# A change to a kernel

A Trainium2 kernel in raw Bass. Each change is traced through the code before it is run; then its result is given, and at the end why.

## The inputs

From the reference program:

~~~python
kernel_name = 'mk_xattn_ffn_d1_seqx_r4_4fec20'
~~~

The reference program's inputs, by name, type and shape:

~~~text
x: float32 [2, 1024, 256]
ctx_1024: float32 [2, 64, 256]
mask_BxS2_bk0: bool [2, 64]
L0_xattn_ln_x_w: float32 [256]
L0_xattn_ln_x_b: float32 [256]
L0_xattn_ln_l_w: float32 [256]
L0_xattn_ln_l_b: float32 [256]
L0_xattn_Wq: float32 [256, 512]
L0_xattn_Wkv: float32 [256, 1024]
L0_xattn_q_scale: float32 [64]
L0_xattn_k_scale: float32 [64]
L0_xattn_Wo: float32 [512, 256]
L0_xattn_ln_o_w: float32 [256]
L0_xattn_ln_o_b: float32 [256]
L0_ffn_router_w: float32 [256, 16]
L0_ffn_expert_bias: float32 [16]
L0_ffn_shared_w1: float32 [1, 256, 1024]
L0_ffn_shared_w2: float32 [1, 256, 1024]
L0_ffn_shared_w3: float32 [1, 1024, 256]
L0_ffn_routed_w1: float32 [16, 256, 256]
L0_ffn_routed_w2: float32 [16, 256, 256]
L0_ffn_routed_w3: float32 [16, 256, 256]
~~~

## The kernel

This version passes the check below. Parts that the changes do not touch are left out, as marked.

~~~python
from contextlib import ExitStack
import concourse.bass as bass
from concourse import mybir
F32 = mybir.dt.float32
F32R = mybir.dt.float32r
I32 = mybir.dt.int32
ACT = mybir.ActivationFunctionType
ALU = mybir.AluOpType
AX = mybir.AxisListType
B, S, D = 2, 1024, 256
M = 64
H, DH = 8, 64
INNER = H * DH
P = 128
DK = D // P
TQ = S // P
TK = TQ + 1
NT = B * TQ
BH = B * H
QC = 512
CH = S // QC
SCALE = 8.0
LN_EPS, L2_EPS = 1e-5, 1e-12
MASKED = -1e30
E, HID = 16, 256
SH = 1024
SU = SH // P
GR = 512
RCOL = 32
RT = P // RCOL
RR = TQ // RT
NG = NT * P // GR
TOP = 2
NS = (TOP * NT * P + E * (P - 1)) // P
NGAT = 3
FAR = 99.0
PAIRS = B * H // 2
NCH = PAIRS * CH
BATCH = 3
PHASES = TK // BATCH
RING = 3
# ... lines 42 to 48 stand in the diff
    eng.wait_ge(sem, value)
def build(nc, x, ctx, mask, ln_x_w, ln_x_b, ln_l_w, ln_l_b, wq, wkv, q_scale, k_scale, wo,
          ln_o_w, ln_o_b, router_w, expert_bias, sw1, sw2, sw3, rw1, rw2, rw3, out, dbg=None):
    es = ExitStack()
    def sb(name, shape, dt=F32, stack=es):
        return stack.enter_context(nc.sbuf_tensor(name, shape, dt))
    def sem(name):
# ... lines 56 to 61 stand in the diff
    zero = sb("zero", [P, 1])
    zrow = sb("zrow", [P, D])
    lnw = sb("lnw", [P, 2, 2, DK])
    qks = sb("qks", [P, 2])
    maskf = sb("maskf", [P, B])
    mask_i = sb("mask_i", [M, B], I32)
    maskrow_i = sb("maskrow_i", [P, B, M], I32)
    wr = sb("wr", [P, DK, RCOL])
    ebias = sb("ebias", [P, E])
    exps = sb("exps", [P, NS + 1], I32)
    posi = sb("posi", [P, NT, TOP], I32)
    gate = sb("gate", [P, NT, TOP])
    st = sb("st", [P, 2, 6])
    mv = sb("mv", [P, 2, 2])
    sd = sb("sd", [P, 2, 1])
    rs = sb("rs", [P, 2, 1])
    first = ExitStack()
    wqkv = sb("wqkv", [P, DK, 3 * INNER], stack=first)
    xin = sb("xin", [P, 2, D], stack=first)
    xn = sb("xn", [P, 2, D], stack=first)
    xn2 = sb("xn2", [P, 2, D], stack=first)
    xT = sb("xT", [P, 2, DK, P], stack=first)
    sq = sb("sq", [P, 2, INNER], stack=first)
    ssq = sb("ssq", [P, 2 * H], stack=first)
    nrm = sb("nrm", [P, 2 * H], stack=first)
    rnr = sb("rnr", [P, 2 * H], stack=first)
    first_end = nc.sbuf_bytes_remaining
    first.close()
# ... lines 90 to 95 left out
    gat = [sb(f"slot_result{i}", [P, TOP, D], stack=moe) for i in range(NGAT)]
    moe.close()
    early = ExitStack()
    prob = sb("prob", [P, PROBS, 2, QC], stack=early)
    early.enter_context(nc.sbuf_tensor("rest_of_first", [P, (nc.sbuf_bytes_remaining - first_end) // 4], F32))
    att = ExitStack()
    on = sb("on", [P, TQ, B, INNER], stack=att)
    kn = sb("kn", [P, TK, B, INNER], stack=att)
    vn = sb("vn", [P, TK, B, INNER], stack=att)
    k_hi, k_lo, q_hi, q_lo = [], [], [], []
    for i in range(2):
        k_hi.append(sb(f"k_hi{i}", [P, TK * P], F32R, att))
        k_lo.append(sb(f"k_lo{i}", [P, TK * P], F32R, att))
        q_hi.append(sb(f"q_hi{i}", [P, S], F32R, att))
        q_lo.append(sb(f"q_lo{i}", [P, S], F32R, att))
# ... lines 111 to 122 stand in the diff
    att_end = nc.sbuf_bytes_remaining
    att.close()
    ffn = ExitStack()
    w3r = sb("w3r", [P, E, HID // P, D], stack=ffn)
    x2 = sb("x2", [P, NT, D], stack=ffn)
    xf = sb("xf", [P, NT, D], stack=ffn)
    xfT = sb("xfT", [P, DK, NT * P], stack=ffn)
    w12r = sb("w12r", [P, E, DK, 2 * HID], stack=ffn)
# ... lines 131 to 137 stand in the diff
    W12_AT = 4 * (B * H * TQ * DH + 3 * NT * D)
    CST_AT = 4 * (TQ + 2 * TK) * B * INNER
    rt.enter_context(nc.sbuf_tensor("below_consts", [P, CST_AT // 4], F32))
    below_bytes = nc.sbuf_bytes_remaining
    wo_sb = sb("wo_sb", [P, INNER // P, D], stack=rt)
    lno = sb("lno", [P, 2, D], stack=rt)
    xres = sb("xres", [P, 2, 2, D], stack=rt)
    yn = sb("yn", [P, 2, D], stack=rt)
    cst_bytes = below_bytes - nc.sbuf_bytes_remaining
    onehot = [sb(f"onehot{k}", [P, NT, E], stack=rt) for k in range(TOP)]
    logits = sb("logits", [P, RR, B * P], stack=rt)
    score = sb("score", [P, NT, E], stack=rt)
    sel = sb("sel", [P, NT, E], stack=rt)
    work = [sb(f"work{k}", [P, NT, E], stack=rt) for k in range(2)]
    best = sb("best", [P, NT], stack=rt)
# ... lines 153 to 166 left out
    rt_bytes = below_bytes - nc.sbuf_bytes_remaining
    PER_E = 4 * DK * 2 * HID
    OVER_C = (CST_AT - W12_AT) // PER_E
    OVER_R = (CST_AT + cst_bytes - W12_AT) // PER_E
    OVER_END = -(-(CST_AT + rt_bytes - W12_AT) // PER_E)
    rt.close()
    early.close()
    bank = [es.enter_context(nc.psum_tensor(f"bank{i}", [P, 512], F32)) for i in range(8)]
    ident_made, ln_loaded, w_loaded = sem("ident_made"), sem("ln_weights_loaded"), sem("projections_loaded")
    consts_loaded, consts_made, masks_made = sem("consts_loaded"), sem("consts_made"), sem("masks_made")
    xs_zeroed = sem("xs_zeroed")
    x_loaded, x_used, var_ready, rs_ready = sem("x_loaded"), sem("x_used"), sem("var_ready"), sem("rs_ready")
    xnorm_ready, xt_turned, xT_ready = sem("xnorm_ready"), sem("xt_turned"), sem("xT_ready")
    q_made, k_made, v_made = sem("q_made"), sem("k_made"), sem("v_made")
    sq_ready, ssq_ready, nrm_ready = sem("sq_ready"), sem("ssq_ready"), sem("nrm_ready")
    q_used, k_used, v_used = sem("q_used"), sem("k_used"), sem("v_used")
    ring_made, ring_used, hi_ready = sem("ring_made"), sem("ring_used"), sem("hi_ready")
# ... lines 184 to 189 stand in the diff
    xf_ready, xf_turned, xf_moved = sem("xf_ready"), sem("xf_turned"), sem("xf_moved")
    logits_made, logits_ready, logits_turned = sem("logits_made"), sem("logits_ready"), sem("logits_turned")
    d_consts, score_ready, taken_ready, counts_made, routed = (sem("d_consts"), sem("score_ready"),
                                                              sem("taken_ready"), sem("counts_made"), sem("routed"))
    placed, gates_ready, scattered = sem("placed"), sem("gates_ready"), sem("scattered")
    w12s_loaded, w3s_loaded, wr_loaded = sem("w12s_loaded"), sem("w3s_loaded"), sem("routed_weights_loaded")
    hid_made, sil_ready, hid_ready, ysh_made, ysh_added = (sem("hid_made"), sem("sil_ready"), sem("hid_ready"),
                                                         sem("ysh_made"), sem("ysh_added"))
    slot_loaded = [sem(f"slot_loaded{i}") for i in range(4)]
    slot_turned, slotT_ready, w_placed, rh_made = (sem("slot_turned"), sem("slotT_ready"), sem("w_placed"),
                                                   sem("rh_made"))
    rsil_ready, rg_ready, ry_made, yo_ready = sem("rsil_ready"), sem("rg_ready"), sem("ry_made"), sem("yo_ready")
    yo_stored = [sem(f"yo_stored{i}") for i in range(2)]
    gathered = [sem(f"gathered{i}") for i in range(NGAT)]
    combined, out_stored = sem("combined"), sem("out_stored")
# ... lines 205 to 222 left out
    TURN_AT = {0: (0, 1), 1: (2, 3, 4)}
    K_LEFT, K_RIGHT, Q_LEFT, Q_RIGHT, K_CTX = range(TURNS)
    ring_at, ring_order = {}, []
    def ring_put(*key):
        ring_at[key] = len(ring_order)
        ring_order.append(key)
    def ring_rounds(i, numbers):
        for r in numbers:
            if r is not None:
                ring_put("piece", i, r, 0)
                ring_put("piece", i, r, 1)
    for g in range(TURNS):
        ring_put("turn", 0, g)
    ring_rounds(0, range(NROUND))
    for i in range(PAIRS):
        ring_put("neg", i)
        for f in range(CH * PHASES):
            if i + 1 < PAIRS:
                for g in TURN_AT.get(f, ()):
                    ring_put("turn", i + 1, g)
                ring_rounds(i + 1, ROUNDS.get(f, ()))
            if f == PHASES:
                ring_put("sum", 2 * i)
# ... lines 246 to 251 stand in the diff
    LOW, HIGH = slice(0, DH), slice(DH, P)
    GB = NG - 1
    FIRST = 2
    EARLY = FIRST
    COUNT_AT = 15
    def beside(n):
        t = FIRST + n // 2
        return t if n >= 0 and n % 2 == 0 and t < TQ else None
    def cbanks(t, late=False):
        i = 4 if t == 0 else 2 if t == EARLY and not late else 6
        return bank[i], bank[i + 1]
    block = es.enter_context(nc.Block())
    @block.sync
    def _(sp):
        c = consts_loaded
        def load_x(t, kind):
            wait(sp, x_used, t)
            for b in range(B):
                if kind == "latent":
# ... lines 271 to 277 left out
            sp.dma_start(wqkv[:, k, INNER:], wkv[k * P:(k + 1) * P, :]).then_inc(w_loaded, 16)
        for r in range(2):
            sp.dma_start(qks[r * DH:(r + 1) * DH, 0:1], q_scale.rearrange("(p a) -> p a", a=1)).then_inc(c, 16)
            sp.dma_start(qks[r * DH:(r + 1) * DH, 1:2], k_scale.rearrange("(p a) -> p a", a=1)).then_inc(c, 16)
        for b in range(B):
            sp.dma_start(mask_i[:, b:b + 1], mask[b, :].rearrange("(m a) -> m a", a=1)).then_inc(c, 16)
        for r in (0, DH):
            sp.dma_start(maskrow_i[r:r + 1, :, :], mask.rearrange("(a b) m -> a b m", a=1)).then_inc(c, 16)
        sp.dma_start(ebias[:, :], expert_bias.rearrange("(a d) -> a d", a=1).to_broadcast([P, E])).then_inc(c, 16)
        sp.dma_start(wr[:, :, 0:E], router_w.rearrange("(k p) e -> p k e", p=P)).then_inc(c, 16)
        with sp.Fori(1, TQ) as t:
            load_x(t, "latent")
        load_x(TQ, "context")
        sp.wait_ge(masks_made, 1)
        for s in range(NS):
# ... lines 293 to 298 stand in the diff
        sp.dma_start(lno[:, 1, :], ln_o_b.rearrange("(a d) -> a d", a=1).to_broadcast([P, D])).then_inc(c_loaded, 16)
        def load_res(t):
            wait(sp, xres_used, t - 1)
            for b in range(B):
# ... lines 303 to 308 stand in the diff
            load_res(t)
        def load_w12(e):
            sp.dma_start(w12r[:, e, :, 0:HID], rw1[e].rearrange("(k p) h -> p k h", p=P)).then_inc(wr_loaded, 16)
            sp.dma_start(w12r[:, e, :, HID:], rw2[e].rearrange("(k p) h -> p k h", p=P)).then_inc(wr_loaded, 16)
        with sp.Fori(0, OVER_C) as e:
            load_w12(e)
        with sp.Fori(OVER_END, E) as e:
            load_w12(e)
        sp.wait_ge(y_made, TQ)
        with sp.Fori(0, E) as e:
            sp.dma_start(w3r[:, e, :, :], rw3[e].rearrange("(k p) d -> p k d", p=P)).then_inc(wr_loaded, 16)
        sp.wait_ge(xf_ready, TQ)
        for e in range(OVER_C, OVER_R):
            load_w12(e)
        sp.wait_ge(gates_ready, 1)
# ... lines 324 to 326 left out
        def slot(s, i, c):
            if inside(s + 3):
                wait(sp, slot_turned, s)
# ... lines 330 to 345 left out
    def _(pool):
        g = nc.gpsimd
        g.memset(half[:, :, :], -0.5)
        g.memset(eps[:, :, :], LN_EPS)
        g.memset(ident[:, :], 0.0)
        g.memset(wr[:, :, E:], 0.0)
        g.drain()
        g.affine_select(out=ident[:, :], in_=ident[:, :], compare_op=ALU.not_equal, fill=1.0,
                        base=0, pattern=[[-1, P]], channel_multiplier=1)
        g.drain().then_inc(ident_made, 1)
        def deviations(made, count, ready):
            pool.wait_ge(made, count)
            g.tensor_tensor(sd[:, :, :], mv[:, :, 1:2], eps[:, :, :], ALU.add)
            g.drain()
            g.tensor_tensor(rs[:, :, :], sd[:, :, :], half[:, :, :], ALU.pow).then_inc(ready, 1)
# ... lines 361 to 367 stand in the diff
        g.memset(maskrow[:, :, :].bitcast(F32), 0.0)
        g.drain()
        def stage_a(t):
            deviations(var_ready, 2 * t + 3, rs_ready)
            if not (isinstance(t, int) and t == TQ - 1):
                deviations(var_ready, 2 * t + 4, rs_ready)
        stage_a(0)
        pool.wait_ge(consts_loaded, 16 * NC_CONST)
        g.tensor_scalar(maskf[0:M, :], mask_i[:, :], -1.0, -MASKED, ALU.add, ALU.mult)
        for r in (0, DH):
            g.drain()
            g.tensor_scalar(maskrow[r:r + 1, :, :], maskrow_i[r:r + 1, :, :], -1.0, -MASKED, ALU.add, ALU.mult)
            g.drain()
            g.memset(firstrow[r:r + 1, :].bitcast(F32), 1.0)
            g.drain()
        g.tensor_scalar(qks[:, 0:1], qks[:, 0:1], SCALE, None, ALU.mult)
        for r in (0, DH):
            g.affine_select(out=own_tile[:, :], in_=own_tile[:, :], compare_op=ALU.not_equal, fill=1.0,
                            base=-r, pattern=[[-1, TQ]], channel_multiplier=1)
            g.drain()
        g.drain().then_inc(masks_made, 1)
        with pool.Fori(1, TQ - 1) as t:
            stage_a(t)
# ... lines 391 to 397 stand in the diff
            for kt in range(2, ADDS):
                pool.wait_ge(probs_ready, 2 * (n + kt + 1))
                pool.wait_ge(summed, ADDS * m + kt - 1)
                g.tensor_tensor(acc[:, m % 2, :, :], acc[:, m % 2, :, :], prob[:, (n + kt) % PROBS, :, :],
                                ALU.add).then_inc(summed, 1)
            pool.wait_ge(tail_ready, m + 1)
            pool.wait_ge(summed, ADDS * (m + 1) - 1)
            g.tensor_tensor(acc[:, m % 2, :, :], acc[:, m % 2, :, :], tail[:, :, :], ALU.add).then_inc(summed, 1)
        pool.wait_ge(o_ready, NCH)
        g.memset(upper[:, :], 1.0)
        g.memset(allones[:, :], 1.0)
        g.iota(number_i[:, :], pattern=[[1, E]], base=-int(FAR), channel_multiplier=0)
        g.iota(slot_i[:, :], pattern=[[1, NS + 1]], base=0, channel_multiplier=0)
        g.drain()
        g.tensor_copy(number[:, :], number_i[:, :])
# ... lines 413 to 417 left out
        def add_bias(t):
            pool.wait_ge(xres_loaded[t % 2], 32 * (t // 2 + 1))
            g.tensor_tensor(xres[:, t % 2, :, :], xres[:, t % 2, :, :], lno[:, 1, :].unsqueeze(1).to_broadcast([P, 2, D]),
                            ALU.add).then_inc(xres_ready, 1)
# ... lines 422 to 436 left out
        for n in range(NT):
            wait(pool, combined, n - NGAT + 1)
# ... lines 439 to 443 left out
    def _(pe):
        mm_ = nc.tensor.matmul
        pe.wait_ge(ident_made, 1)
        def turn_x(t):
            pe.wait_ge(xnorm_ready, t + 1)
            for c in range(B):
                for k in range(DK):
                    last = nc.tensor.transpose(bank[c][:, k * P:(k + 1) * P], xn2[:, c, k * P:(k + 1) * P], ident[:, :])
                last.then_inc(xt_turned, 1)
        def project(n, c, j):
            made, used = ((q_made, q_used), (k_made, k_used), (v_made, v_used))[j]
            pe.wait_ge(xT_ready, n + 1)
            wait(pe, used, n - 1)
            for k in range(DK):
                last = mm_(bank[2 + 3 * c + j][:, :], xT[:, c, k, :], wqkv[:, k, j * INNER:(j + 1) * INNER],
# ... lines 459 to 461 left out
        def stage_a(t):
            for j in range(3):
                project(2 * t, 0, j)
            for j in range(2):
                project(2 * t + 1, 1, j)
            turn_x(t + 1)
            project(2 * t + 1, 1, 2)
        pe.wait_ge(w_loaded, 16 * 2 * DK)
        pair_loop(pe, stage_a, TQ)
        for c in range(B):
            for j in (1, 2):
                project(NT + c, c, j)
        pe.wait_ge(q_used, NT)
        pe.wait_ge(k_used, NT + B)
        pe.wait_ge(v_used, NT + B)
# ... lines 477 to 483 stand in the diff
            cols = slice(j * P, (j + 1) * P)
            src, first, n = {K_LEFT: (kn, 0, 4), K_RIGHT: (kn, 4, 4), K_CTX: (kn, TQ, 1),
                             Q_LEFT: (on, 0, 4), Q_RIGHT: (on, 4, 4)}[g]
            dst = ring_slot("turn", i, g)
            for a in range(n):
                last = nc.tensor.transpose(dst[:, a * P:(a + 1) * P], src[:, first + a, b, cols], ident[:, :])
            last.then_inc(ring_made, 1)
        def piece_round(i, r):
            p, b = i % 2, i // (PAIRS // B)
            two = [ring_slot("piece", i, r, h) for h in range(2)]
# ... lines 494 to 507 stand in the diff
                        start=True, stop=False, skip_group_check=True)
                for t in range(TQ):
                    for h, rows in enumerate((LOW, HIGH)):
                        last = mm_(two[h][:, t * M:(t + 1) * M], q_hi[p][rows, t * P:(t + 1) * P],
                                   k_hi[p][rows, S:S + M], start=False, stop=(t == TQ - 1), skip_group_check=True)
                        if t == TQ - 1:
                            last.then_inc(ring_made, 1)
        def turn_neg(i):
            dst = ring_slot("neg", i)
            pe.wait_ge(neg_ready, i + 1)
            nc.tensor.transpose(dst[:, 0:P], zneg[:, :, :].rearrange("p a d -> p (a d)"), ident[:, :])\
                .then_inc(ring_made, 1)
        def score_slot(i, s):
            p = i % 2
            c, kt = divmod(s, TK)
            n = SLOTS * i + s
            keys, queries = slice(kt * P, (kt + 1) * P), slice(c * QC, (c + 1) * QC)
# ... lines 525 to 531 stand in the diff
                        stop=False)
# ... lines 533 to 539 stand in the diff
        def weigh(n):
            m, kt = divmod(n, TK)
            i = m // CH
# ... lines 543 to 549 stand in the diff
            last.then_inc(pv_done, 1)
        def total(m):
# ... lines 552 to 558 stand in the diff
        for r in range(NROUND):
            piece_round(0, r)
        def stage_b(i):
            more = i + 1 < PAIRS
            turn_neg(i)
            for f in range(CH * PHASES):
                rounds = ROUNDS.get(f, (None,) * 4) if more else (None,) * 4
                if more:
                    for g in TURN_AT.get(f, ()):
                        turn_heads(i + 1, g)
                if rounds[0] is not None:
                    piece_round(i + 1, rounds[0])
                for a in range(BATCH):
                    score_slot(i, BATCH * f + a)
                    if rounds[a + 1] is not None:
                        piece_round(i + 1, rounds[a + 1])
                for a in range(BATCH):
                    n = SLOTS * i + BATCH * (f - 1) + a
                    if n >= 0:
                        weigh(n)
                if f == PHASES:
# ... lines 580 to 582 left out
        for i in range(PAIRS):
            stage_b(i)
        for a in range(BATCH):
            weigh(SLOTS * PAIRS - BATCH + a)
        total(NCH - 1)
        pe.wait_ge(o_ready, NCH)
        pe.wait_ge(c_loaded, 48)
        def project_o(t):
# ... lines 591 to 594 left out
            for c in range(B):
                for j in range(4):
                    last = mm_(cbanks(t)[0][:, c * D:(c + 1) * D], on[:, t, c, j * P:(j + 1) * P], wo_sb[:, j, :],
# ... lines 598 to 608 left out
        def route(r):
            pe.wait_ge(xf_moved, RT * (r + 1))
            pe.wait_ge(y_used, RT * (r + 1))
            for k in range(DK):
                for i in range(RT):
                    t = RT * r + i
                    last = mm_(bank[6][i * RCOL:(i + 1) * RCOL, 0:B * P], wr[:, k, :],
                               xfT[:, k, 2 * t * P:(2 * t + 2) * P], start=(k == 0), stop=(k == DK - 1))
            last.then_inc(logits_made, 1)
        def turn_logits():
            pe.wait_ge(logits_ready, RR)
            for r in range(RR):
                for c in range(B):
                    j = B * r + c
                    last = nc.tensor.transpose(bank[6][:, j * P:(j + 1) * P], logits[:, r, c * P:(c + 1) * P],
# ... lines 624 to 629 left out
        def count_tokens():
# ... lines 631 to 633 left out
            mm_(bank[6][:, 0:E], upper[:, :], taken[:, :], start=True, stop=True)
            mm_(bank[7][:, 0:E], allones[:, :], taken[:, :], start=True, stop=True).then_inc(counts_made, 1)
        def hidden(g, u):
            n = SU * g + u
            wait(pe, hid_ready, n - 1)
            for w in range(2):
                for k in range(DK):
                    last = mm_(bank[2 * (u % 2) + w][:, :], w12s[:, k, w, u * P:(u + 1) * P],
                               xfT[:, k, bass.ds(g * GR, GR)], start=(k == 0), stop=(k == DK - 1))
            last.then_inc(hid_made, 1)
        def down(g, u, beside_pair=None):
            pe.wait_ge(hid_ready, SU * g + u + 1)
            if u == 0:
                wait(pe, ysh_added, g)
                pe.wait_ge(w3s_loaded, 16)
            for j in range(4):
                if j == 2 and beside_pair is not None:
                    turn_xf(beside_pair)
                last = mm_(bank[4 + j // 2][:, (j % 2) * D:(j % 2 + 1) * D], gsh[:, u % 2, j * P:(j + 1) * P],
# ... lines 653 to 681 left out
        def turn_slot(s, i, c):
            pe.wait_ge(slot_loaded[c % 4], 16 * (i + c // 4 + 1))
            for k in range(DK):
                last = nc.tensor.transpose(bank[c % 2][:, k * P:(k + 1) * P], xsl[:, c % 4, k * P:(k + 1) * P],
                                           ident[:, :])
            last.then_inc(slot_turned, 1)
        def slot_hidden(s, p):
            pe.wait_ge(slotT_ready, s + 1)
            pe.wait_ge(w_placed, s + 1)
            wait(pe, rg_ready, s - 1)
            for j in range(2 * HID // P):
                for k in range(DK):
                    last = mm_(bank[2 + p][:, j * P:(j + 1) * P], w_slot[:, p, k, j * P:(j + 1) * P], xsT[:, p, k, :],
                               start=(k == 0), stop=(k == DK - 1))
            last.then_inc(rh_made, 1)
        def slot_down(s, p):
            e = nc.tensor.value_load(exps[0:1, bass.ds(s, 1)], min_val=0, max_val=E - 1)
            pe.wait_ge(rg_ready, s + 1)
            wait(pe, yo_ready, s - 1)
            for k in range(HID // P):
                last = mm_(bank[6 + p][:, 0:D], rgT[:, p, k * P:(k + 1) * P], w3r[:, e, k, :],
# ... lines 703 to 716 left out
    def _(act):
        a = nc.scalar.activation
        for kind, vecs in enumerate(((ln_l_w, ln_l_b), (ln_x_w, ln_x_b))):
            for i, vec in enumerate(vecs):
                for k in range(DK):
                    act.dma_start(lnw[:, kind, i, k:k + 1],
                                  vec[k * P:(k + 1) * P].rearrange("(p a) -> p a", a=1)).then_inc(ln_loaded, 16)
        def affine(n, c, kind):
            act.wait_ge(xt_turned, n + 1)
            wait(act, v_made, n - 1)
            for k in range(DK):
                last = a(xT[:, c, k, :], bank[c][:, k * P:(k + 1) * P], ACT.Identity,
                         scale=lnw[:, kind, 0, k:k + 1], bias=lnw[:, kind, 1, k:k + 1])
            last.then_inc(xT_ready, 1)
        def square(n, c, i):
            wait(act, ssq_ready, n)
            act.wait_ge((q_made, k_made)[i], n + 1)
            a(sq[:, i, :], bank[2 + 3 * c + i][:, :], ACT.Square).then_inc(sq_ready, 1)
        def keep_v(t, n, c):
            act.wait_ge(v_made, n + 1)
            a(vn[:, t, c, :], bank[4 + 3 * c][:, :], ACT.Copy).then_inc(v_used, 1)
# ... lines 738 to 763 left out
        def round_heads(i, g):
            p = i % 2
            u = ring_at[("turn", i, g)]
            act.wait_ge(ring_made, u + 1)
            if g in (Q_LEFT, Q_RIGHT):
                cols = slice((g - Q_LEFT) * QC, (g - Q_LEFT + 1) * QC)
                last = a(q_hi[p][:, cols], ring_bank(u)[:, :], ACT.Copy, scale=qks[:, 0:1])
            else:
                cols = slice(S, S + P) if g == K_CTX else slice(g * QC, (g + 1) * QC)
                last = a(k_hi[p][:, cols], ring_bank(u)[:, 0:cols.stop - cols.start], ACT.Copy, scale=qks[:, 1:2])
            last.then_inc(hi_ready, 1)
        def exponentials(i, s):
            n = SLOTS * i + s
            kt = s % TK
            old = n - PROBS
            wait(act, pv_done, old + 1)
            if old >= 0:
                m, k = divmod(old, TK)
                if k < ADDS:
                    act.wait_ge(summed, ADDS * m + max(k, 1))
                else:
                    act.wait_ge(tail_ready, m + 1)
            bias = maskf[:, i // (PAIRS // B):i // (PAIRS // B) + 1] if kt == TK - 1 else zero[:, :]
# ... lines 787 to 800 stand in the diff
            act.wait_ge(xf_turned, t + 1)
            src = cbanks(t, True)[1][:, :].rearrange("p (c k n) -> p k c n", c=B, k=DK)
            dst = xfT[:, :, 2 * t * P:(2 * t + 2) * P].rearrange("p k (c n) -> p k c n", c=B)
            a(dst, src, ACT.Copy).then_inc(xf_moved, 1)
        def copy_logits(r):
            act.wait_ge(logits_made, r + 1)
            a(logits[:, r, :], bank[6][:, 0:B * P], ACT.Copy).then_inc(logits_ready, 1)
        def make_scores():
            act.wait_ge(logits_turned, 1)
            for r in range(RR):
                src = bank[6][:, B * r * P:B * (r + 1) * P].rearrange("p (c i e) -> p i c e", c=B, e=RCOL)
                dst = score[:, RT * B * r:RT * B * (r + 1), :].rearrange("p (i c) e -> p i c e", c=B)
                last = a(dst, src[:, :, :, 0:E], ACT.Sigmoid)
            last.then_inc(score_ready, 1)
        for t in range(FIRST):
            copy_xfT(t)
        def shared(g):
            for u in range(SU):
# ... lines 819 to 825 left out
                wait(act, hid_ready, n - 1)
                a(sil[:, u % 2, :], bank[2 * (u % 2)][:, :], ACT.Silu).then_inc(sil_ready, 1)
# ... lines 828 to 831 left out
        def copy_slotT(s, p):
            act.wait_ge(slot_turned, s + 1)
            a(xsT[:, p, :, :], bank[p][:, 0:D].rearrange("p (k n) -> p k n", k=DK), ACT.Copy).then_inc(slotT_ready, 1)
        def slot_silu(s, p):
            act.wait_ge(rh_made, s + 1)
            wait(act, rg_ready, s - 1)
            a(sil[:, p, 0:HID], bank[2 + p][:, 0:HID], ACT.Silu).then_inc(rsil_ready, 1)
        def copy_result(s, p, before):
            act.wait_ge(ry_made, s + 1)
            wait(act, yo_stored[p], 16 * before)
            a(yo[:, p, :], bank[6 + p][:, 0:D], ACT.Copy).then_inc(yo_ready, 1)
# ... lines 843 to 854 left out
    def _(dve):
# ... lines 856 to 864 left out
        def normalise(dst, src, done):
            for c in range(B):
                last = v.tensor_scalar(dst(c), src(c), mv[:, c, 0:1], rs[:, c, :], ALU.subtract, ALU.mult)
            last.then_inc(done, 1)
        def sum_squares(n, latent, sq_at):
            for j, i in enumerate((0, 1) if latent else (1,)):
                dve.wait_ge(sq_ready, sq_at + j + 1)
                last = v.tensor_reduce(ssq[:, i * H:(i + 1) * H], sq[:, i, :].rearrange("p (h d) -> p h d", d=DH),
                                       AX.X, ALU.add)
            last.then_inc(ssq_ready, 1)
        def divide_qk(t, n, c, latent):
# ... lines 876 to 878 left out
            v.reciprocal(rnr[:, :], rnr[:, :])
            v.drain()
            for i, used, dst in ((0, q_used, on), (1, k_used, kn)) if latent else ((1, k_used, kn),):
                rows = dst[:, t, c, :].rearrange("p (h d) -> p h d", d=DH)
                v.tensor_tensor(rows, bank[2 + 3 * c + i][:, :].rearrange("p (h d) -> p h d", d=DH),
                                rnr[:, i * H:(i + 1) * H].unsqueeze(2).to_broadcast([P, H, DH]),
                                ALU.mult).then_inc(used, 1)
# ... lines 886 to 921 left out
        def split_heads(i, g):
            p = i % 2
            u = ring_at[("turn", i, g)]
            dve.wait_ge(hi_ready, TURNS * i + g + 1)
            if g in (Q_LEFT, Q_RIGHT):
                cols = slice((g - Q_LEFT) * QC, (g - Q_LEFT + 1) * QC)
                hi, lo, scale = q_hi[p], q_lo[p], qks[:, 0:1]
            else:
                cols = slice(S, S + P) if g == K_CTX else slice(g * QC, (g + 1) * QC)
                hi, lo, scale = k_hi[p], k_lo[p], qks[:, 1:2]
            v.scalar_tensor_tensor(lo[:, cols], ring_bank(u)[:, 0:cols.stop - cols.start], scale, hi[:, cols],
                                   ALU.mult, ALU.subtract).then_inc(ring_used, 1)
        def reduce_round(i, r):
            for h in range(2):
                u = ring_at[("piece", i, r, h)]
                dve.wait_ge(ring_made, u + 1)
                if r < CH * TQ:
                    t, c = divmod(r, CH)
                    v.tensor_reduce(mx[:, h, t, c:c + 1], ring_bank(u)[:, :], AX.X, ALU.max).then_inc(ring_used, 1)
                else:
                    v.tensor_reduce(mx[:, h, :, CH], ring_bank(u)[:, :].rearrange("p (t m) -> p t m", m=M), AX.X,
                                    ALU.max).then_inc(ring_used, 1)
        def negate(i):
            v.drain()
            v.tensor_reduce(mm[:, :, :], mx[:, :, :, :], AX.X, ALU.max)
            v.drain()
            if i:
                dve.wait_ge(ring_made, ring_at[("neg", i - 1)] + 1)
            v.tensor_scalar(zneg[:, :, 0:TQ], mm[:, :, :], -1.0, None, ALU.mult).then_inc(neg_ready, 1)
        def keep_neg(i):
            u = ring_at[("neg", i)]
            dve.wait_ge(ring_made, u + 1)
            wait(dve, scores_made, 2 * SLOTS * i)
            for z, done in enumerate((neg_row, ring_used)):
                n = TQ // CH
                v.tensor_tensor(neg_max[:, z * QC:(z + 1) * QC].rearrange("p (t c) -> p t c", c=P),
                                ring_bank(u)[:, 0:P].unsqueeze(1).to_broadcast([P, n, P]),
# ... lines 959 to 980 stand in the diff
            reduce_round(0, r)
        negate(0)
        def stage_b(i):
            more = i + 1 < PAIRS
            for f in range(CH * PHASES):
                if f == 0:
                    keep_neg(i)
                    if i:
                        add_tail(2 * i - 1)
                if f == PHASES:
                    add_tail(2 * i)
                if more:
                    for g in TURN_AT.get(f, ()):
                        split_heads(i + 1, g)
# ... lines 995 to 1004 stand in the diff
            stage_b(i)
        add_tail(NCH - 1)
        divide(NCH - 1)
        v.drain()
        dve.wait_ge(c_loaded, 48)
        def product(g, u):
            n = SU * g + u
            dve.wait_ge(sil_ready, n + 1)
            v.tensor_tensor(gsh[:, u % 2, :], sil[:, u % 2, :], bank[2 * (u % 2) + 1][:, :], ALU.mult).then_inc(hid_ready, 1)
        def add_shared(g):
            dve.wait_ge(ysh_made, g + 1)
            for j in range(2):
                rows = x2[:, 4 * g + 2 * j:4 * g + 2 * j + 2, :]
                last = v.tensor_tensor(rows, bank[4 + j][:, :].rearrange("p (c d) -> p c d", c=2), rows, ALU.add)
            last.then_inc(ysh_added, 1)
            v.drain()
        def stage_c(t):
# ... lines 1022 to 1024 left out
            for c in range(B):
                last = v.scalar_tensor_tensor(yn[:, c, :], y(c), mv[:, c, 0:1], lno[:, 0, :], ALU.subtract, ALU.mult)
# ... lines 1027 to 1030 left out
            for c in range(B):
                last = v.scalar_tensor_tensor(x2[:, 2 * t + c, :], yn[:, c, :], rs[:, c, :], xres[:, t % 2, c, :],
                                              ALU.mult, ALU.add)
# ... lines 1034 to 1055 left out
        def over_tiles(ap):
            return ap.unsqueeze(1).to_broadcast([P, NT, E])
        def over_experts(ap):
            return ap.unsqueeze(2).to_broadcast([P, NT, E])
        v.tensor_tensor(sel[:, :, :], score[:, :, :], over_tiles(ebias[:, :]), ALU.add)
        v.drain()
        for k in range(TOP):
# ... lines 1063 to 1066 left out
            v.tensor_tensor(work[0][:, :, :], work[0][:, :, :], over_tiles(number[:, :]), ALU.mult)
# ... lines 1068 to 1073 left out
            if k < TOP - 1:
                v.scalar_tensor_tensor(sel[:, :, :], onehot[k][:, :, :], MASKED, sel[:, :, :], ALU.mult, ALU.add)
                v.drain()
        v.tensor_tensor(work[0][:, :, :], onehot[0][:, :, :], onehot[1][:, :, :], ALU.add)
        v.drain()
        v.tensor_reduce(taken[:, :], work[0][:, :, :].rearrange("p n e -> p e n"), AX.X, ALU.add).then_inc(taken_ready, 1)
# ... lines 1080 to 1083 left out
        while step < NT:
            v.tensor_copy(work[1 - src][:, 0:step, :], work[src][:, 0:step, :])
            v.tensor_tensor(work[1 - src][:, step:NT, :], work[src][:, step:NT, :], work[src][:, 0:NT - step, :], ALU.add)
            v.drain()
            src, step = 1 - src, 2 * step
        before = work[src]
        shared_product()
        dve.wait_ge(counts_made, 1)
        v.tensor_scalar(tiles_f[:, :], bank[7][:, 0:E], float(P - 1), None, ALU.add)
# ... lines 1093 to 1102 left out
        while step < E:
            v.tensor_copy(ends[1 - src][:, 0:step], ends[src][:, 0:step])
            v.tensor_tensor(ends[1 - src][:, step:E], ends[src][:, step:E], ends[src][:, 0:E - step], ALU.add)
# ... lines 1106 to 1111 left out
        v.tensor_scalar(offs[:, :], offs[:, :], float(P), None, ALU.mult)
        v.drain()
        v.tensor_tensor(offs[:, :], offs[:, :], bank[6][:, 0:E], ALU.add)
        v.drain()
        v.tensor_tensor(before[:, :, :], before[:, :, :], over_tiles(offs[:, :]), ALU.add)
        v.drain()
        for k in range(TOP):
            v.tensor_tensor(sel[:, :, :], onehot[k][:, :, :], before[:, :, :], ALU.mult)
            v.drain()
            v.tensor_reduce(posf[:, :], sel[:, :, :], AX.X, ALU.add)
# ... lines 1122 to 1126 left out
        v.tensor_tensor(passed[:, :, :], end[0:1, :].unsqueeze(1).to_broadcast([1, NS + 1, E]),
                        slot_f[:, :].unsqueeze(2).to_broadcast([1, NS + 1, E]), ALU.is_le)
        v.drain()
        v.tensor_reduce(passed_sum[:, :], passed[:, :, :], AX.X, ALU.add)
# ... lines 1131 to 1136 left out
        for k in range(TOP):
            v.tensor_tensor(work[0][:, :, :], onehot[k][:, :, :], score[:, :, :], ALU.mult)
            v.drain()
            v.tensor_reduce(gate[:, :, k], work[0][:, :, :], AX.X, ALU.add)
# ... lines 1141 to 1147 left out
        def slot_product(s, p):
            dve.wait_ge(rsil_ready, s + 1)
            wait(dve, ry_made, s - 1)
            v.tensor_tensor(rgT[:, p, :], sil[:, p, 0:HID], bank[2 + p][:, HID:], ALU.mult).then_inc(rg_ready, 1)
# ... lines 1152 to 1161 left out
        def combine(n):
            dve.wait_ge(gathered[n % NGAT], 32 * (n // NGAT + 1))
            for k in range(TOP):
                last = v.scalar_tensor_tensor(x2[:, n, :], gat[n % NGAT][:, k, :], gate[:, n, k:k + 1], x2[:, n, :],
                                              ALU.mult, ALU.add)
# ... lines 1167 to 1186 left out
def kernel(**inputs):
# ... lines 1188 to 1192 left out
    for name in _INS:
# ... lines 1194 to 1197 left out
        args.append(nc.dram_tensor(f"in_{name}", a.shape, mybir.dt.from_np(a.dtype), kind="ExternalInput").ap())
    out = nc.dram_tensor("out", (B, S, D), F32, kind="ExternalOutput").ap()
# ... lines 1200 to 1202 left out
~~~

## The check

Each version is built for the chip and then run in the instruction-level simulator with its race detector on. The run must end, and the outputs must be finite and agree with the reference within bounds. A version can fail by a data race, a semaphore race, a deadlock, NaN or inf, wrong values, a read of memory that it has not written, or a refusal by the build. The simulator fills memory that was never written with NaN and refuses most reads of bytes that still belong to an earlier tile.

## Change 1, to the kernel above

~~~diff
--- before.py
+++ after.py
@@ -42,7 +42,8 @@
 SLOTS = CH * TK
 PROBS = 2 * BATCH
 TURNS = 5
-ADDS = TK - 2
+LAST = 3
+ADDS = TK - LAST
 def wait(eng, sem, value):
     if isinstance(value, int) and value <= 0:
         return
@@ -56,6 +57,7 @@
         return es.enter_context(nc.semaphore(name))
     xs_dram = nc.dram_tensor("slot_rows", (NS * P, D), F32, kind="Internal").ap()
     ys_dram = nc.dram_tensor("slot_results", (NS * P, D), F32, kind="Internal").ap()
+    rec_dram = nc.dram_tensor("row_sum_reciprocals", (2, 2 * QC), F32, kind="Internal").ap()
     ident = sb("ident", [P, P])
     half = sb("half", [P, 2, 1])
     eps = sb("eps", [P, 2, 1])
@@ -111,12 +113,14 @@
     neg_max = sb("neg_max", [P, S], F32R, att)
     acc = sb("acc", [P, 2, 2, QC], stack=att)
     tail = sb("tail", [P, 2, QC], stack=att)
-    rec = sb("rec", [P, QC], stack=att)
+    rec = sb("rec", [P, 2, QC], stack=att)
+    o_raw = sb("o_raw", [P, 2, QC], stack=att)
+    spread = sb("spread", [P, 2 * QC // P], stack=att)
+    spread_rec = sb("spread_rec", [P, 2 * QC // P], stack=att)
     zneg = sb("zneg", [P, 2, DH], stack=att)
     maskrow = sb("maskrow", [P, B, M], F32R, att)
     firstrow = sb("firstrow", [P, P], F32R, att)
     ones_r = sb("ones_r", [P, P], F32R, att)
-    ones = sb("ones", [P, DH], stack=att)
     mx = sb("mx", [P, 2, TQ, CH + 1], stack=att)
     mm = sb("mm", [P, 2, TQ], stack=att)
     own_tile = sb("own_tile", [P, TQ], stack=att)
@@ -131,7 +135,8 @@
     w3s = sb("w3s", [P, SU, D], stack=ffn)
     sil = sb("sil", [P, 2, GR], stack=ffn)
     gsh = sb("gsh", [P, 2, GR], stack=ffn)
-    assert nc.sbuf_bytes_remaining <= att_end
+    if nc.sbuf_bytes_remaining > att_end:
+        ffn.enter_context(nc.sbuf_tensor("rest_of_att", [P, (nc.sbuf_bytes_remaining - att_end) // 4], F32))
     w12s = sb("w12s", [P, DK, 2, SH], stack=ffn)
     ffn.close()
     rt = ExitStack()
@@ -184,6 +189,8 @@
     neg_ready, neg_row = sem("neg_ready"), sem("neg_row")
     scores_made, probs_ready, pv_done = sem("scores_made"), sem("probs_ready"), sem("pv_done")
     summed, tail_ready, o_ready = sem("summed"), sem("tail_ready"), sem("o_ready")
+    sum_kept, o_kept, sum_spread = sem("sum_kept"), sem("o_kept"), sem("sum_spread")
+    rec_ready, rec_stored, rec_loaded = sem("rec_ready"), sem("rec_stored"), sem("rec_loaded")
     c_loaded, xres_ready, xres_used = sem("c_loaded"), sem("xres_ready"), sem("xres_used")
     xres_loaded = [sem(f"xres_loaded{i}") for i in range(2)]
     y_made, y_used, cvar_ready, crs_ready = sem("y_made"), sem("y_used"), sem("cvar_ready"), sem("crs_ready")
@@ -246,6 +253,10 @@
             if f == 0 and i:
                 ring_put("sum", 2 * i - 1)
     ring_put("sum", NCH - 1)
+    def ring_freed(n):
+        return sum(key[0] != "sum" for key in ring_order[:n])
+    def ring_kept(n):
+        return sum(key[0] == "sum" for key in ring_order[:max(n, 0)])
     def ring_bank(u):
         return bank[4 + u % RING]
     O_BANK = 7
@@ -293,6 +304,21 @@
             sp.dma_start(xs_dram[s * P:(s + 1) * P, :], zrow[:, :]).then_inc(xs_zeroed, 16)
         for w, src in enumerate((sw1, sw2)):
             sp.dma_start(w12s[:, :, w, :], src[0].rearrange("(k p) h -> p k h", p=P)).then_inc(w12s_loaded, 16)
+        def spread_sums(m):
+            sp.wait_ge(sum_kept, m + 1)
+            wait(sp, rec_ready, m)
+            sp.dma_start(spread[:, :].rearrange("(h a) c -> h a c", h=2),
+                         rec[0:P:DH, m % 2, :].rearrange("h (a c) -> h a c", c=2 * QC // P)).then_inc(sum_spread, 16)
+        def repeat_rec(m):
+            sp.wait_ge(rec_ready, m + 1)
+            sp.dma_start(rec_dram[m % 2, :].rearrange("(p c) -> p c", p=P), spread_rec[:, :]).then_inc(rec_stored, 16)
+            sp.wait_ge(rec_stored, 16 * (m + 1))
+            for h, rows in enumerate((LOW, HIGH)):
+                sp.dma_start(rec[rows, m % 2, :], rec_dram[m % 2:m % 2 + 1, h * QC:(h + 1) * QC].to_broadcast([DH, QC]))\
+                    .then_inc(rec_loaded, 16)
+        for m in range(NCH - 3):
+            spread_sums(m)
+            repeat_rec(m)
         sp.wait_ge(scores_made, 2 * SLOTS * (PAIRS - 1))
         sp.dma_start(wo_sb[:, :, :], wo.rearrange("(k p) d -> p k d", p=P)).then_inc(c_loaded, 16)
         sp.dma_start(lno[:, 0, :], ln_o_w.rearrange("(a d) -> a d", a=1).to_broadcast([P, D])).then_inc(c_loaded, 16)
@@ -303,6 +329,9 @@
                 sp.dma_start(xres[:, t % 2, b, :], x[b, bass.ds(t * P, P), :]).then_inc(xres_loaded[t % 2], 16)
         load_res(0)
         load_res(1)
+        for m in range(NCH - 3, NCH - 1):
+            spread_sums(m)
+            repeat_rec(m)
         sp.wait_ge(o_ready, NCH)
         sp.dma_start(w3s[:, :, :], sw3[0].rearrange("(u p) d -> p u d", p=P)).then_inc(w3s_loaded, 16)
         for t in range(2, TQ):
@@ -361,7 +390,7 @@
         deviations(var_ready, 1, rs_ready)
         deviations(var_ready, 2, rs_ready)
         g.memset(firstrow[:, :].bitcast(F32), 0.0)
-        for buf, value in ((maskf, MASKED), (zrow, 0.0), (own_tile, 0.0), (zero, 0.0), (ones, 1.0)):
+        for buf, value in ((maskf, MASKED), (zrow, 0.0), (own_tile, 0.0), (zero, 0.0)):
             g.memset(buf[:, :], value)
         g.memset(zneg[:, :, :], 0.0)
         g.memset(ones_r[:, :].bitcast(F32), 1.0)
@@ -391,7 +420,8 @@
         stage_a(TQ - 1)
         for m in range(NCH):
             n = TK * m
-            wait(pool, o_ready, m - 1)
+            if m >= 2:
+                pool.wait_ge(ring_made, ring_at[("sum", m - 2)] + 1)
             pool.wait_ge(probs_ready, 2 * (n + 2))
             g.tensor_tensor(acc[:, m % 2, :, :], prob[:, n % PROBS, :, :], prob[:, (n + 1) % PROBS, :, :],
                             ALU.add).then_inc(summed, 1)
@@ -477,7 +507,9 @@
         pe.wait_ge(masks_made, 1)
         def ring_slot(*key):
             u = ring_at[key]
-            wait(pe, ring_used, u + 1 - RING)
+            if u >= RING:
+                wait(pe, ring_used, ring_freed(u + 1 - RING))
+                wait(pe, sum_kept, ring_kept(u + 1 - RING))
             return ring_bank(u)
         def turn_heads(i, g):
             b, j = divmod(i, PAIRS // B)
@@ -494,14 +526,14 @@
             if r < CH * TQ:
                 t, c = divmod(r, CH)
                 if r == 0:
-                    pe.wait_ge(ring_used, ring_at[("turn", i, Q_LEFT)] + 1)
+                    pe.wait_ge(ring_used, ring_freed(ring_at[("turn", i, Q_LEFT)] + 1))
                 if t == TQ // 2 and c == 0:
-                    pe.wait_ge(ring_used, ring_at[("turn", i, Q_RIGHT)] + 1)
+                    pe.wait_ge(ring_used, ring_freed(ring_at[("turn", i, Q_RIGHT)] + 1))
                 for h, rows in enumerate((LOW, HIGH)):
                     mm_(two[h][:, :], q_hi[p][rows, t * P:(t + 1) * P], k_hi[p][rows, c * QC:(c + 1) * QC],
                         start=True, stop=True).then_inc(ring_made, 1)
             else:
-                pe.wait_ge(ring_used, ring_at[("turn", i, K_CTX)] + 1)
+                pe.wait_ge(ring_used, ring_freed(ring_at[("turn", i, K_CTX)] + 1))
                 for h, rows in enumerate((LOW, HIGH)):
                     mm_(two[h][:, :].rearrange("p (t m) -> p t m", m=M), firstrow[rows, :],
                         maskrow[rows, b, :].unsqueeze(1).to_broadcast([DH, TQ, M]),
@@ -525,7 +557,7 @@
             two = bank[2 * (n % 2)], bank[2 * (n % 2) + 1]
             wait(pe, probs_ready, 2 * (n - 1))
             if s == 0:
-                pe.wait_ge(ring_used, ring_at[("turn", i, K_CTX)] + 1)
+                pe.wait_ge(ring_used, ring_freed(ring_at[("turn", i, K_CTX)] + 1))
             for lhs, rhs in ((k_hi[p], q_hi[p]), (k_hi[p], q_lo[p]), (k_lo[p], q_hi[p])):
                 for h, rows in enumerate((LOW, HIGH)):
                     mm_(two[h][:, :], lhs[rows, keys], rhs[rows, queries], start=(lhs is k_hi[p] and rhs is q_hi[p]),
@@ -533,7 +565,7 @@
             if s == 0:
                 pe.wait_ge(neg_row, i + 1)
             if s == TK:
-                pe.wait_ge(ring_used, ring_at[("neg", i)] + 1)
+                pe.wait_ge(ring_used, ring_freed(ring_at[("neg", i)] + 1))
             for h, rows in enumerate((LOW, HIGH)):
                 mm_(two[h][:, :], ones_r[rows, :], neg_max[rows, queries], start=False, stop=True)\
                     .then_inc(scores_made, 1)
@@ -543,7 +575,7 @@
             b, j = divmod(i, PAIRS // B)
             pe.wait_ge(probs_ready, 2 * (n + 1))
             if kt == 0:
-                wait(pe, o_ready, m)
+                wait(pe, o_kept, m)
             for h, rows in enumerate((LOW, HIGH)):
                 last = mm_(bank[O_BANK][rows, :], vn[:, kt, b, (2 * j + h) * DH:(2 * j + h + 1) * DH],
                            prob[:, n % PROBS, h, :], start=(kt == 0), stop=(kt == TK - 1))
@@ -552,7 +584,7 @@
             dst = ring_slot("sum", m)
             pe.wait_ge(summed, ADDS * (m + 1))
             for h, rows in enumerate((LOW, HIGH)):
-                last = mm_(dst[rows, :], ones[:, :], acc[:, m % 2, h, :], start=True, stop=True)
+                last = mm_(dst[rows, :], ones_r[:, 0:DH].bitcast(F32), acc[:, m % 2, h, :], start=True, stop=True)
             last.then_inc(ring_made, 1)
         for g in range(TURNS):
             turn_heads(0, g)
@@ -787,14 +819,28 @@
             for h in range(2):
                 act.wait_ge(scores_made, 2 * n + h + 1)
                 a(prob[:, n % PROBS, h, :], bank[2 * (n % 2) + h][:, :], ACT.Exp, bias=bias).then_inc(probs_ready, 1)
+        def keep_sum(m):
+            u = ring_at[("sum", m)]
+            act.wait_ge(ring_made, u + 1)
+            wait(act, o_ready, m - 1)
+            a(rec[:, m % 2, :], ring_bank(u)[:, :], ACT.Copy).then_inc(sum_kept, 1)
+        def keep_o(m):
+            act.wait_ge(pv_done, TK * (m + 1))
+            a(o_raw[:, m % 2, :], bank[O_BANK][:, :], ACT.Copy).then_inc(o_kept, 1)
         for g in range(TURNS):
             round_heads(0, g)
         def stage_b(i):
             for s in range(SLOTS):
-                if s % BATCH == 0 and i + 1 < PAIRS:
-                    for g in TURN_AT.get(s // BATCH, ()):
+                f, a_ = divmod(s, BATCH)
+                if a_ == 0 and i + 1 < PAIRS:
+                    for g in TURN_AT.get(f, ()):
                         round_heads(i + 1, g)
+                m = 2 * i - 1 if f == 1 else 2 * i if f == PHASES + 1 else -1
+                if a_ == 0 and m >= 0:
+                    keep_sum(m)
                 exponentials(i, s)
+                if a_ == 0 and m >= 0:
+                    keep_o(m)
         for i in range(PAIRS):
             stage_b(i)
         def copy_xfT(t):
@@ -959,22 +1005,33 @@
                                 own_tile[:, z * n:(z + 1) * n].unsqueeze(2).to_broadcast([P, n, P]),
                                 ALU.mult).then_inc(done, 1)
         def add_tail(m):
-            n = TK * m + TK - 2
+            n = TK * m + ADDS
             dve.wait_ge(probs_ready, 2 * (n + 2))
             wait(dve, summed, ADDS * m)
-            v.tensor_tensor(tail[:, :, :], prob[:, n % PROBS, :, :], prob[:, (n + 1) % PROBS, :, :],
-                            ALU.add).then_inc(tail_ready, 1)
+            v.tensor_tensor(tail[:, :, :], prob[:, n % PROBS, :, :], prob[:, (n + 1) % PROBS, :, :], ALU.add)
+            v.drain()
+            dve.wait_ge(probs_ready, 2 * (n + LAST))
+            v.tensor_tensor(tail[:, :, :], tail[:, :, :], prob[:, (n + 2) % PROBS, :, :], ALU.add).then_inc(tail_ready, 1)
         def divide(m):
             i, c = divmod(m, CH)
             b, j = divmod(i, PAIRS // B)
-            u = ring_at[("sum", m)]
-            dve.wait_ge(ring_made, u + 1)
-            v.reciprocal(rec[:, :], ring_bank(u)[:, :]).then_inc(ring_used, 1)
-            v.drain()
-            dve.wait_ge(pv_done, TK * (m + 1))
-            v.tensor_tensor(on[:, 4 * c:4 * c + 4, b, j * P:(j + 1) * P],
-                            bank[O_BANK][:, :].rearrange("p (t q) -> p t q", q=P),
-                            rec[:, :].rearrange("p (t q) -> p t q", q=P), ALU.mult).then_inc(o_ready, 1)
+            if m == NCH - 1:
+                u = ring_at[("sum", m)]
+                dve.wait_ge(ring_made, u + 1)
+                v.reciprocal(rec[:, m % 2, :], ring_bank(u)[:, :])
+                v.drain()
+                dve.wait_ge(pv_done, TK * (m + 1))
+                o = bank[O_BANK][:, :]
+            else:
+                dve.wait_ge(rec_loaded, 32 * (m + 1))
+                dve.wait_ge(o_kept, m + 1)
+                o = o_raw[:, m % 2, :]
+            v.tensor_tensor(on[:, 4 * c:4 * c + 4, b, j * P:(j + 1) * P], o.rearrange("p (t q) -> p t q", q=P),
+                            rec[:, m % 2, :].rearrange("p (t q) -> p t q", q=P), ALU.mult).then_inc(o_ready, 1)
+        def invert_sums(m):
+            dve.wait_ge(sum_spread, 16 * (m + 1))
+            wait(dve, rec_stored, 16 * m)
+            v.reciprocal(spread_rec[:, :], spread[:, :]).then_inc(rec_ready, 1)
         for g in range(TURNS):
             split_heads(0, g)
         for r in range(NROUND):
@@ -995,10 +1052,11 @@
                     for r in ROUNDS.get(f, ()):
                         if r is not None:
                             reduce_round(i + 1, r)
-                if f == PHASES:
-                    divide(2 * i)
-                if f == 0 and i:
-                    divide(2 * i - 1)
+                for m, first in ((2 * i - 1, 0), (2 * i, PHASES)):
+                    if f == first + 1 and m >= 0:
+                        invert_sums(m)
+                    if f == first + 2 and m >= 0:
+                        divide(m)
             if more:
                 negate(i + 1)
         for i in range(PAIRS):
~~~

### Trace

1. The diff in order.
- `LAST = 3`: `ADDS` goes from 7 to 6.
- New DRAM `rec_dram` (2, 1024).
- `rec` is doubled, `o_raw`, `spread` and `spread_rec` are added, `ones` is dropped. The `att_end` assert becomes padding.
- Six new semaphores.
- `ring_freed` and `ring_kept` count non-sum and sum ring entries.
- sync gets `spread_sums` and `repeat_rec`.
- pool: the `ones` memset goes, and the wait before reusing `acc` becomes `ring_made`.
- PE: ring waits are split over `ring_used` and `sum_kept`, `weigh` waits on `o_kept`, and `total` uses `ones_r`.
- ACT gets `keep_sum` and `keep_o`.
- DVE: a three-part `add_tail`, a new `divide`, and `invert_sums`.

2. Constants: TQ=8, TK=9, BATCH=3, PHASES=3, CH=2, SLOTS=18, PROBS=6, PAIRS=8, NCH=16, RING=3. `ADDS` = 6 means pool adds tiles 0..5 and the tail takes tiles 6, 7 and 8 (`n = TK * m + ADDS`). Pool increments `summed` once for tiles 0 and 1, then for kt = 2..5 (4 times), then for the tail: 6 per chunk. That equals `summed >= ADDS * (m + 1)` in `total`. The tail add waits for `ADDS * (m + 1) - 1` = 5 at m=0. The counts agree.

3. Reuse of `prob`. For an old tile k of 6, 7 or 8, `exponentials` takes `tail_ready, m + 1`, and that increment is on the second tail add, after all three reads. For k<6 it waits `ADDS * m + max(k, 1)`: k=5 gives 5, the increment for kt=5. Two tail adds on one engine with `v.drain()` between them read `tail` in order. Closed.

4. `acc` reuse. Pool at m=2 waits `ring_made >= ring_at[("sum", 0)] + 1`, and `total(0)` makes that increment on its last matmul. MATMULs complete in program order by the Trainium skill's TensorE page, so both reads of `acc` are finished. Closed.

5. `ones_r` is memset to 1.0 through an F32 view, with shape [P, P]. `ones_r[:, 0:DH].bitcast(F32)` gives the same [P, 64] of ones that `ones` held. `pe.wait_ge(masks_made, 1)` follows the memset. Closed.

6. Counting the ring. Entries at or below index u-3 must be free. DVE increments `ring_used` once for each of turn, piece and neg, in ring order. Sums no longer increment it: `divide` lost `.then_inc(ring_used, 1)`, and `keep_sum` increments `sum_kept`. `ring_freed(u + 1 - RING)` and `ring_kept(u + 1 - RING)` split the old count exactly. As counts they are right. Whether the ACT side can deliver `sum_kept` in time is a question of order.

7. Pair i=0. `sum 0` enters the ring at f=3 after that phase's pieces. At f=4 PE may use two further slots before it needs `sum_kept >= 1`. `TURN_AT` has no entry for 4, so at s=12 ACT goes to `keep_sum(0)` first, waiting only for `ring_made` of the sum. PE makes that in f=3 after `summed` reaches 6. Nothing holds it back. The chain runs on to `o_kept`, through which `weigh` at kt=0 of chunk 1 becomes free: `keep_o(0)` needs `pv_done >= 9`, and those nine weighs are issued by f=3. Closed for pair 0.

8. Pair i=1, phase f=0. The ring order is neg 1, then turns 0 and 1 of pair 2 (`TURN_AT[0] = (0, 1)`), any pieces, then `if f == 0 and i: ring_put("sum", 2 * i - 1)`, which is sum 1. Call its index U. Phase f=1 starts with `TURN_AT[1] = (2, 3, 4)`, so Q_LEFT is U+1, Q_RIGHT is U+2 and K_CTX is U+3. Index U+3 has the same `4 + u % RING` bank as U.

9. PE at f=1 for pair 2. `turn_heads(2, 2)` and `turn_heads(2, 3)` need entries up to U-2 and U-1, which hold no unkept sum. `turn_heads(2, 4)` calls `ring_slot` with u=U+3. It executes `wait(pe, sum_kept, ring_kept(U + 1))`. `ring_order[:U + 1]` holds sum 0 and sum 1, so the value is 2. Only `keep_sum(1)` can raise `sum_kept` from 1 to 2.

10. ACT at i=1, s=3: f=1, a_=0. The printed order is `for g in TURN_AT.get(f, ()): round_heads(i + 1, g)` and only afterwards `if a_ == 0 and m >= 0: keep_sum(m)`, where m = 2*1-1 = 1. `round_heads(2, 4)` does `act.wait_ge(ring_made, u + 1)` with u=U+3, so it needs U+4. PE has incremented `ring_made` once per ring entry up to U+2, which is U+3 in value. The missing increment is on K_CTX's transposes, which sit behind PE's `sum_kept >= 2`.

11. Could another instruction break the circle? `sum_kept` is incremented in `keep_sum` alone, and `ring_made` on PE alone. PE is in order and blocked in `turn_heads`. ACT is blocked in `round_heads`, whose successor is `keep_sum(1)`. Pair 0 at f=1 had m=-1 and no earlier sum, so it does not meet this. Formerly the slot was released by `divide(2i - 1)` on DVE at the end of f=0, ahead of phase 1's turns. The circle is therefore closed and independent of timing.

12. Remaining places. `spread[:, :].rearrange("(h a) c -> h a c", h=2)` is an SBUF destination whose second dim steps partitions. The Trainium skill's DMA page says such a pattern builds and mis-addresses on the chip. How the simulator treats it is not shown. If it followed the chip, `invert_sums(0)` would read unwritten `spread` in pair 0. `rec_dram` write and read are separated by `rec_stored`, and `rec` is reloaded only after `rec_ready`, which follows the completed spread. `keep_sum(m)` waits `o_ready >= m - 1` before it overwrites `rec` and, through engine order, `o_raw`. The attention area grows by 2048 + 4096 + 64 - 256 = 5952 bytes per partition.

13. Weighing. The circle between PE's K_CTX slot wait and ACT's `round_heads` before `keep_sum(1)` is certain on every schedule, at pair 1. The partition-stepping destination is a possible earlier failure that rests on simulator behaviour not shown. The forecast is a hang in the second pair.

Verdict before the run: it deadlocks (chance of passing: 4 in 100).

### Result

The version was refused by the build.

~~~text
AssertionError: Cannot rearrange SBTensorHandle or PSumTensorHandle across different partitions
  line 1258, in kernel: build(nc, *args, out)
  line 275, in build: @block.sync
  line 320, in _: spread_sums(m)
  line 310, in spread_sums: sp.dma_start(spread[:, :].rearrange("(h a) c -> h a c", h=2),
~~~

## Trying a fix

Step 12 named this destination: at build line 310, "(h a) c" makes `spread`'s second dim step partitions, which the message refuses. DRAM can regroup instead. Steps 9 to 11 also named a hidden circle: `round_heads` on K_CTX precedes `keep_sum(1)`, so both are mended.

~~~diff
--- before.py
+++ after.py
@@ -308,6 +308,9 @@
             sp.wait_ge(sum_kept, m + 1)
             wait(sp, rec_ready, m)
-            sp.dma_start(spread[:, :].rearrange("(h a) c -> h a c", h=2),
-                         rec[0:P:DH, m % 2, :].rearrange("h (a c) -> h a c", c=2 * QC // P)).then_inc(sum_spread, 16)
+            for h in range(2):
+                sp.dma_start(rec_dram[m % 2:m % 2 + 1, h * QC:(h + 1) * QC], rec[h * DH:h * DH + 1, m % 2, :])\
+                    .then_inc(sum_spread, 16)
+            sp.wait_ge(sum_spread, 48 * m + 32)
+            sp.dma_start(spread[:, :], rec_dram[m % 2, :].rearrange("(p c) -> p c", p=P)).then_inc(sum_spread, 16)
         def repeat_rec(m):
             sp.wait_ge(rec_ready, m + 1)
@@ -833,10 +836,10 @@
             for s in range(SLOTS):
                 f, a_ = divmod(s, BATCH)
+                m = 2 * i - 1 if f == 1 else 2 * i if f == PHASES + 1 else -1
+                if a_ == 0 and m >= 0:
+                    keep_sum(m)
                 if a_ == 0 and i + 1 < PAIRS:
                     for g in TURN_AT.get(f, ()):
                         round_heads(i + 1, g)
-                m = 2 * i - 1 if f == 1 else 2 * i if f == PHASES + 1 else -1
-                if a_ == 0 and m >= 0:
-                    keep_sum(m)
                 exponentials(i, s)
                 if a_ == 0 and m >= 0:
@@ -1030,5 +1033,5 @@
                             rec[:, m % 2, :].rearrange("p (t q) -> p t q", q=P), ALU.mult).then_inc(o_ready, 1)
         def invert_sums(m):
-            dve.wait_ge(sum_spread, 16 * (m + 1))
+            dve.wait_ge(sum_spread, 48 * (m + 1))
             wait(dve, rec_stored, 16 * m)
             v.reciprocal(spread_rec[:, :], spread[:, :]).then_inc(rec_ready, 1)
~~~

Every SBUF side now keeps its partitions in dim 0. Two stores and one load give 48 per chunk, and `rec_dram` row reuse is ordered through `rec_loaded`, `o_ready` and `sum_kept`. With `keep_sum` first, ACT needs only the sum made in the phase before, so the circle opens. The remaining risk is a hidden race, or wrong counts in a left-out line. A pass is likely. Chance of passing: 80 in 100.

The patched version passed the check.

The pass confirms that the build accepts the rerouted spread and that the version as patched runs to the end; it was not run on a chip. No run tested the `keep_sum` hunk alone. The patch cures the fault. It gives up the direct SBUF move for a DRAM round trip with one more wait. "ACT needs only the sum" is false: `keep_sum` also has `wait(act, o_ready, m - 1)`.

## Why change 1 failed

The deciding rule is the builder's own: a `rearrange` of a raw SBUF tensor (SBTensorHandle) may not divide its partition dim. The Trainium skill's DMA page gives the reason: the partition comes from dim 0 alone. Before the change no transfer was needed here, since `v.reciprocal(rec[:, :], ring_bank(u)[:, :])` read the sums straight from PSUM. The DVE also freed the sum's slot itself, ahead of the next phase's turns.

On a chip. The build refuses this version, so no program exists and nothing reaches a chip.

The trace in hindsight. Step 12 went wrong in one point. It quoted the very destination, then took from the DMA page that such a pattern builds, and asked only what the simulator would do. Whether the builder's `rearrange` accepts a divided partition dim was not asked. Step 13 then ranked the hang first, although a refusal by the build precedes every run.

The circle of steps 8 to 11 holds when recounted: `ring_kept(U + 1)` is 2, ACT needs `ring_made` at U+4, and `keep_sum(1)` stood behind `round_heads`. The hang itself was not run. The patched version does not have the circle, because `keep_sum(m)` now precedes the `round_heads` loop. The 5952 bytes of growth also recount correctly.

To carry over. When a change adds a DMA with a rearranged SBUF operand, check first whether the pattern divides the partition dim, since this builder refused such a view before any semaphore order mattered.
